# A change to a kernel

A Trainium2 kernel in raw Bass. Each change is traced through the code before it is run; then its result is given, and at the end why.

## The inputs

From the reference program:

~~~python
kernel_name = 'mk_adj_preln_d4_adj_256_12f801'
~~~

The reference program's inputs, by name, type and shape:

~~~text
x: float32 [32, 512, 256]
adj: int32 [32, 512, 512]
L0_gnn_gamma1: float32 [256]
L0_gnn_beta1: float32 [256]
L0_gnn_gamma2: float32 [256]
L0_gnn_beta2: float32 [256]
L0_gnn_W1: float32 [256, 1024]
L0_gnn_b1: float32 [1024]
L0_gnn_W2: float32 [1024, 256]
L0_gnn_b2: float32 [256]
L1_gnn_W: float32 [256, 256]
L1_gnn_a: float32 [128, 4]
L2_gnn_W_proj: float32 [256, 256]
L2_gnn_attn_src: float32 [4, 64]
L2_gnn_attn_dst: float32 [4, 64]
L3_gnn_Wq: float32 [256, 256]
L3_gnn_bq: float32 [256]
L3_gnn_Wk: float32 [256, 256]
L3_gnn_bk: float32 [256]
L3_gnn_Wv: float32 [256, 256]
L3_gnn_bv: float32 [256]
L3_gnn_Wo: float32 [256, 256]
L3_gnn_bo: float32 [256]
~~~

## The kernel

This version passes the check below. Parts that the changes do not touch are left out, as marked.

~~~python
from contextlib import ExitStack
import numpy as np
import concourse.bass as bass
from concourse import mybir
F32 = mybir.dt.float32
BF16 = mybir.dt.bfloat16
I32 = mybir.dt.int32
ALU = mybir.AluOpType
ACT = mybir.ActivationFunctionType
AX = mybir.AxisListType
N = 512
D = 256
NT = 4
NB = 32
NS = 3
# ... lines 16 to 37 left out
        self.sem, self.per = sem, per
    def at(self, b, i):
        return self.sem, b * self.per + i + 1
class Landing:
    def __init__(self, sems, per=1):
        self.sems, self.per = sems, per
    def of(self, b):
        return self.sems[b % NS]
    def at(self, b):
        return self.sems[b % NS], 16 * self.per * (b // NS + 1)
# ... lines 48 to 60 stand in the diff
    def __init__(self, nc, ctx, x_d, adj_d, w_d, t_d, out_d):
        self.t_d = t_d
        self.nc, self.x_d, self.adj_d, self.w_d, self.out_d = nc, x_d, adj_d, w_d, out_d
        def sb(name, shape, dt=F32):
            return ctx.enter_context(nc.sbuf_tensor(name, shape, dt))
        def ps(name, shape=(128, 512), dt=F32):
            return ctx.enter_context(nc.psum_tensor(name, list(shape), dt))
        def sem(name):
            return ctx.enter_context(nc.semaphore(name))
        self.W = sb("W", [128, NKEPT])
        self.PP = sb("PP", [128, 8, N])
# ... lines 72 to 77 stand in the diff
        self.onesb = sb("onesb", [128, 128], BF16)
        self.unit = sb("unit", [128, 2, 32])
# ... lines 80 to 86 stand in the diff
        self.reach = sb("reach", [128, 8])
        self.S = ps("S", (128, 4, 512))
        self.O = [ps(f"O{i}") for i in range(2)]
        self.M = [ps(f"M{i}") for i in range(2)]
        self.sets = []
        for k in range(NS):
            s = Set()
            s.x = sb(f"x{k}", [128, NT, D])
            s.mT = sb(f"mT{k}", [128, NT, N], BF16)
            s.m3 = sb(f"m3{k}", [128, NT, N], BF16)
            s.z = sb(f"z{k}", [128, NT, D])
            s.hT = sb(f"hT{k}", [128, 2, N])
            s.V = sb(f"V{k}", [128, NT, D])
            s.g = sb(f"g{k}", [128, 4, N])
            s.adj = s.g[:, :, :].bitcast(I32)
            s.mk = s.V[:, :, :].rearrange("p t d -> p (t d)").bitcast(BF16).rearrange("p (t n) -> p t n", t=NT)
            s.st = sb(f"st{k}", [128, NT, 6])
            s.mv = sb(f"mv{k}", [128, NT, 2])
            s.ve = sb(f"ve{k}", [128, NT])
# ... lines 106 to 119 stand in the diff
            s.OT, s.DT = [s.g[:, 0, :], s.g[:, 2, :]], s.g[:, 3, :]
            s.OT3, s.DT3 = [s.g[:, 0, :], s.g[:, 1, :]], s.g[:, 3, :]
            s.rb = s.z[:, :, :].rearrange("p t d -> p (t d)").rearrange("p (t h r) -> p t h r", t=NT, h=4)
            s.qT, s.kT = s.g[:, 0:2, :], s.g[:, 2:4, :]
            self.sets.append(s)
        self.la = Landing([sem(f"s_la{k}") for k in range(NS)])
        self.lx = Landing([sem(f"s_lx{k}") for k in range(NS)])
        self.lw = {L: Landing([sem(f"s_lw{L}{k}") for k in range(NS)]) for L in (1, 2)}
        self.lt = {L: Landing([sem(f"s_lt{L}{k}") for k in range(NS)]) for L in (1, 2)}
        self.so = Landing([sem(f"s_so{k}") for k in range(NS)])
        self.lm = [Landing([sem(f"s_lm{i}{k}") for k in range(NS)], NT) for i in range(2)]
        self.w_first, self.w_kept = sem("s_wfirst"), sem("s_wkept")
        self.consts, self.wx_ready = sem("s_consts"), sem("s_wx")
        self.bvo, self.b_ready, self.gsum, self.groot, self.reached = (
            sem("s_bvo"), sem("s_bias"), sem("s_gsum"), sem("s_groot"), sem("s_reached"))
        self.chain_v, self.chain_a, self.chain_p = sem("s_chain_dve"), sem("s_chain_act"), sem("s_chain_pool")
        def signal(name):
            per = SIGNALS[name]
# ... lines 138 to 155 stand in the diff
            part(self, b, *which)
    return of_batch
class Steps:
    def __init__(self, e, k):
        self.e, self.k = e, k
        self.seen = {}
        self.freed = {}
        self.count = 0
        self.start()
    def wait_ge(self, sem, n):
        if n > self.seen.get(id(sem), 0):
            self.e.wait_ge(sem, n)
            self.seen[id(sem)] = n
    def take(self, name, release):
        if name in self.freed:
            self.wait_ge(*self.freed[name])
        self.freed[name] = release
    def start(self): pass
    def load(self, b): pass
    def masks(self, b, which): pass
    def masks_t(self, b, which): pass
    def diag(self, b): pass
    def stat0(self, b, t): pass
    def rs(self, b, i): pass
    def nb(self, b, i): pass
    def ln0(self, b, t): pass
    def stat1(self, b, t): pass
    def ln1(self, b, t): pass
# ... lines 184 to 189 stand in the diff
    def resid0(self, b): pass
    def ln2(self, b, t): pass
    def zb(self, b): pass
    def lnz(self, b, L, t): pass
    def tt(self, b, L, kc): pass
    def w1(self, b, mm): pass
    def w2(self, b, t): pass
    def w2s(self, b, t): pass
    def pj(self, b, L, t): pass
    def gmax(self, b, L): pass
    def gprep(self, b, L): pass
    def gvals(self, b, L): pass
    def grow(self, b, L): pass
    def trow(self, b, L): pass
    def tbc(self, b, L): pass
    def gw(self, b, L, c): pass
    def gpv(self, b, L, c): pass
    def gout(self, b, L, pr): pass
    def qk(self, b, i): pass
    def vp(self, b, tp): pass
    def sq3(self, b, kk): pass
# ... lines 211 to 216 stand in the diff
    def rb3(self, b, pr): pass
    def wo(self, b, tp): pass
    def store(self, b): pass
    def end(self): pass
class Pe(Steps):
    def start(self):
        e, k = self.e, self.k
        self.wait_ge(k.w_kept, 16)
        for kc in range(2):
            m = e.matmul(k.M[0][:, 0:256], k.w("bvc")[:, kc:kc + 1].to_broadcast([128, 128]), k.wv("Wo")[:, kc, :],
# ... lines 227 to 230 left out
    def qt(self, b, q):
        e, k, s = self.e, self.k, self.k.sets[b % NS]
        self.wait_ge(k.consts, NCONST)
        self.wait_ge(*k.v0.at(b, 3))
        self.take(f"M{q}", k.qtc.at(b, q))
        for t in range(NT):
            m = e.transpose(k.M[q][:, 128 * t:128 * t + 128], s.V[:, t, 128 * q:128 * q + 128], k.ident[:, :])
        m.then_inc(k.qt.sem, 1)
    @step
    def sc0(self, b, c):
        e, k, s = self.e, self.k, self.k.sets[b % NS]
        q, jt = c // 4, c % 4
        self.wait_ge(*k.qtc.at(b, q))
        for pair in range(2):
            self.take(f"S{pair}", k.e0.at(b, 2 * c + pair))
        for h4 in range(4):
            h = s.hT[32 * h4:32 * h4 + 32, q, :]
            m = e.matmul(k.S[:, h4, :], h[:, 128 * jt:128 * jt + 128], h, start=True, stop=True)
            if h4 % 2:
                m.then_inc(k.sc0.sem, 1)
    @step
    def pv0(self, b, c):
        e, k, s = self.e, self.k, self.k.sets[b % NS]
        q, jt = c // 4, c % 4
# ... lines 255 to 269 stand in the diff
        M = k.M[t % 2]
        self.take(f"M{t % 2}", k.nrm[L].at(b, t))
        if L == 0:
            self.wait_ge(*k.oc0.at(b, 1))
            self.wait_ge(*k.od0.at(b, 0))
        else:
            self.wait_ge(*k.goc[L].at(b, 1))
            self.wait_ge(*k.god[L].at(b, 0))
        for q in range(2):
# ... lines 279 to 284 left out
        m.then_inc(k.b2r[L].sem, 1)
    @step
    def tt(self, b, L, kc):
        e, k, s = self.e, self.k, self.k.sets[b % NS]
        src = s.z if L else s.V
        self.take(f"M{kc}", k.hv[L].at(b, kc))
        for t in range(NT):
            if L:
                self.wait_ge(*k.zr[L].at(b, t))
            else:
                self.wait_ge(*k.y0.at(b, t))
            m = e.transpose(k.M[kc][:, 128 * t:128 * t + 128], src[:, t, 128 * kc:128 * kc + 128], k.ident[:, :])
        m.then_inc(k.tt[L].sem, 1)
    @step
    def w1(self, b, mm):
        e, k, s = self.e, self.k, self.k.sets[b % NS]
        self.wait_ge(*k.hv[0].at(b, 1))
        self.take(f"M{mm % 2}", k.gelu.at(b, mm))
# ... lines 303 to 305 left out
        m.then_inc(k.w1.sem, 1)
    @step
    def w2(self, b, t):
        e, k = self.e, self.k
        w2 = k.w("W2").rearrange("p (c n) -> p c n", c=8)
        self.take(f"M{t % 2}", k.w2a.at(b, t))
        self.wait_ge(k.b_ready, 2)
        e.matmul(k.M[t % 2][:, 0:256], k.onesb[:, :], k.bias["b2"][:, :], start=True, stop=False)
        for kk in range(8):
            self.wait_ge(*k.gelu.at(b, kk))
            m = e.matmul(k.M[t % 2][:, 0:256], k.H[:, kk, 128 * t:128 * t + 128], w2[:, kk, :],
                         start=False, stop=(kk == 7))
        m.then_inc(k.w2.sem, 1)
    @step
    def pj(self, b, L, t):
        e, k, s = self.e, self.k, self.k.sets[b % NS]
        self.wait_ge(*k.hv[L].at(b, 1))
        self.wait_ge(k.wx_ready, 8)
        self.take(f"M{t % 2}", k.pjs[L].at(b, t))
# ... lines 325 to 327 left out
        m.then_inc(k.pj[L].sem, 1)
    @step
    def grow(self, b, L):
        e, k, s = self.e, self.k, self.k.sets[b % NS]
        self.wait_ge(k.consts, NCONST)
        self.wait_ge(*k.gtc[L].at(b, 0))
        self.take("M0", k.spc[L].at(b, 0))
        e.transpose(k.M[0][0:16, 0:128], s.tcg[:, 0, :, :].rearrange("p h t -> p (h t)"),
                    k.ident[:, :]).then_inc(k.srt[L].sem, 1)
    @step
    def gpv(self, b, L, c):
        e, k, s = self.e, self.k, self.k.sets[b % NS]
        pr, jp = c // 2, c % 2
        p = k.PG[jp]
        if jp == 0:
            self.take("O0", k.goc[L].at(b, pr))
        if c == 0:
            self.take("O1", k.god[L].at(b, 0))
        self.wait_ge(*k.gv[L].at(b, 0))
        for u in range(4):
            jt, hh = 2 * jp + u // 2, 2 * pr + u % 2
            self.wait_ge(*k.gm[L].at(b, 4 * c + u))
            for v in range(2):
                r = 64 * (u % 2) + 32 * v
                e.matmul(k.O[0][r:r + 32, :], s.V[:, jt, 64 * hh + 32 * v:64 * hh + 32 * v + 32], p[:, u, :],
# ... lines 353 to 359 stand in the diff
        e, k, s = self.e, self.k, self.k.sets[b % NS]
        mm = i % 2
        self.wait_ge(*k.hv[3].at(b, 1))
        self.take(f"M{mm}", k.qka.at(b, i))
        for kc in range(2):
            m = e.matmul(k.M[mm][:, :], k.wv("Wk" if i > 1 else "Wq")[:, kc, 128 * mm:128 * mm + 128], s.hT[:, kc, :],
                         start=(kc == 0), stop=(kc == 1))
        m.then_inc(k.qk.sem, 1)
    @step
    def vp(self, b, tp):
        e, k, s = self.e, self.k, self.k.sets[b % NS]
        self.wait_ge(*k.hv[3].at(b, 1))
        self.take(f"M{tp}", k.vva.at(b, tp))
        for t in (2 * tp, 2 * tp + 1):
            for kc in range(2):
                m = e.matmul(k.M[tp][:, 256 * (t % 2):256 * (t % 2) + 256], s.hT[:, kc, 128 * t:128 * t + 128],
                             k.wv("Wv")[:, kc, :], start=(kc == 0), stop=(kc == 1))
# ... lines 377 to 387 stand in the diff
        pr, jp = c // 2, c % 2
        self.wait_ge(*k.qka.at(b, 3))
        for ju in range(2):
            jt = 2 * jp + ju
            self.take(f"S{ju}", k.e3.at(b, 2 * c + ju))
            for h in range(2):
                r = 64 * h
                m = e.matmul(k.S[:, 2 * ju + h, :], s.kT[r:r + 64, pr, 128 * jt:128 * jt + 128], s.qT[r:r + 64, pr, :],
                             start=True, stop=True)
            m.then_inc(k.sc3.sem, 1)
    @step
    def pv3(self, b, c):
        e, k, s = self.e, self.k, self.k.sets[b % NS]
        pr, jp = c // 2, c % 2
        p = k.P[jp]
# ... lines 403 to 419 stand in the diff
        self.take("M0", k.r3.at(b, 0))
        self.wait_ge(*k.od3.at(b, 0))
        for t in range(NT):
            m = e.matmul(k.M[0][:, 4 * t:4 * t + 4], s.DT3[:, 128 * t:128 * t + 128],
                         k.e4[:, :, :].rearrange("p a b -> p (a b)"), start=True, stop=True)
        m.then_inc(k.den3.sem, 1)
    @step
    def rb3(self, b, pr):
        e, k, s = self.e, self.k, self.k.sets[b % NS]
        self.take(f"M{1 - pr}", k.o3.at(b, pr))
        self.wait_ge(*k.rbc.at(b, 0))
# ... lines 431 to 433 left out
        m.then_inc(k.rb3.sem, 1)
    @step
    def wo(self, b, tp):
        e, k, s = self.e, self.k, self.k.sets[b % NS]
        self.wait_ge(*k.o3.at(b, 1))
        self.take(f"M{tp}", k.woa.at(b, tp))
        self.wait_ge(k.b_ready, 2)
        for t in (2 * tp, 2 * tp + 1):
            e.matmul(k.M[tp][:, 256 * (t % 2):256 * (t % 2) + 256], k.onesb[:, :], k.bias["bo"][:, :],
# ... lines 443 to 446 left out
        m.then_inc(k.wo.sem, 1)
class Act(Steps):
# ... lines 449 to 451 left out
    def ln0(self, b, t):
        e, k, s = self.e, self.k, self.k.sets[b % NS]
        self.wait_ge(*k.nb[0].at(b, 0))
        if b >= NS:
            self.wait_ge(*k.woa.at(b - NS, 1))
        e.activation(s.z[:, t, :], s.x[:, t, :], ACT.Relu, bias=s.nb[:, t:t + 1],
                     scale=s.rs[:, t:t + 1]).then_inc(k.z0.sem, 1)
    @step
    def ln1(self, b, t):
        e, k, s = self.e, self.k, self.k.sets[b % NS]
        self.wait_ge(*k.nb[1].at(b, 0))
        self.wait_ge(*k.lm[1].at(b))
        e.activation(s.V[:, t, :], s.z[:, t, :], ACT.Identity, bias=s.nb[:, t:t + 1],
                     scale=s.rs[:, t:t + 1]).then_inc(k.v0.sem, 1)
    @step
    def qt(self, b, q):
        e, k, s = self.e, self.k, self.k.sets[b % NS]
        self.wait_ge(*k.qt.at(b, q))
        if b >= NS:
            self.wait_ge(*k.wo.at(b - NS, 1))
        e.activation(s.hT[:, q, :], k.M[q][:, :], ACT.Identity, bias=k.w("be1c")[:, q:q + 1],
                     scale=k.w("g1c")[:, q:q + 1]).then_inc(k.qtc.sem, 1)
    @step
    def sc0(self, b, c):
# ... lines 476 to 481 stand in the diff
            e.activation(p[:, 2 * pair:2 * pair + 2, :], k.S[:, 2 * pair:2 * pair + 2, :], ACT.Exp,
                         bias=k.reach[:, 7:8], scale=SC0).then_inc(k.e0.sem, 1)
    @step
    def out0(self, b, q):
        e, k, s = self.e, self.k, self.k.sets[b % NS]
        self.wait_ge(*k.pv0.at(b, 4 * q + 3))
# ... lines 488 to 493 stand in the diff
        e, k, s = self.e, self.k, self.k.sets[b % NS]
        self.wait_ge(*k.nb[2].at(b, 0))
        e.activation(s.V[:, t, :], s.z[:, t, :], ACT.Identity, bias=s.nb[:, t:t + 1],
                     scale=s.rs[:, t:t + 1]).then_inc(k.y0.sem, 1)
    @step
    def lnz(self, b, L, t):
        e, k, s = self.e, self.k, self.k.sets[b % NS]
        self.wait_ge(*k.nb[2 + L].at(b, 0))
        e.activation(s.z[:, t, :], s.x[:, t, :], ACT.Relu, bias=s.nb[:, t:t + 1],
                     scale=s.rs[:, t:t + 1]).then_inc(k.zr[L].sem, 1)
    @step
    def tt(self, b, L, kc):
        e, k, s = self.e, self.k, self.k.sets[b % NS]
        self.wait_ge(*k.tt[L].at(b, kc))
        if L:
            e.copy(s.hT[:, kc, :], k.M[kc][:, :]).then_inc(k.hv[L].sem, 1)
        else:
            e.activation(s.hT[:, kc, :], k.M[kc][:, :], ACT.Identity, bias=k.w("be2")[:, kc:kc + 1],
                         scale=k.w("g2")[:, kc:kc + 1]).then_inc(k.hv[L].sem, 1)
    @step
    def w1(self, b, mm):
        e, k = self.e, self.k
        self.wait_ge(*k.w1.at(b, mm))
        if b >= 1:
            self.wait_ge(*k.w2.at(b - 1, 3))
        e.activation(k.H[:, mm, :], k.M[mm % 2][:, :], ACT.Gelu,
                     bias=k.w("b1")[:, mm:mm + 1]).then_inc(k.gelu.sem, 1)
    @step
    def pj(self, b, L, t):
        e, k, s = self.e, self.k, self.k.sets[b % NS]
        self.wait_ge(*k.pj[L].at(b, t))
        e.copy(s.V[:, t, :], k.M[t % 2][:, 0:256]).then_inc(k.pjc[L].sem, 1)
    @step
    def gprep(self, b, L):
# ... lines 528 to 536 stand in the diff
    def grow(self, b, L):
        e, k, s = self.e, self.k, self.k.sets[b % NS]
        self.wait_ge(*k.srt[L].at(b, 0))
        if b >= NS:
            self.wait_ge(*k.lw[2].at(b - NS))
        if L == 2:
            self.wait_ge(*k.lw[1].at(b))
        e.copy(s.tr[:, :], k.M[0][0:16, 0:128]).then_inc(k.spc[L].sem, 1)
    @step
    def gout(self, b, L, pr):
        e, k, s = self.e, self.k, self.k.sets[b % NS]
        self.wait_ge(*k.gpv[L].at(b, 2 * pr + 1))
        e.copy(s.OT[pr], k.O[0][:, :]).then_inc(k.goc[L].sem, 1)
        if pr:
            e.copy(s.DT, k.O[1][:, :]).then_inc(k.god[L].sem, 1)
    @step
    def qk(self, b, i):
        e, k, s = self.e, self.k, self.k.sets[b % NS]
        mm = i % 2
        self.wait_ge(*k.qk.at(b, i))
        e.activation((s.kT if i > 1 else s.qT)[:, mm, :], k.M[mm][:, :], ACT.Identity,
                     bias=k.w("bk" if i > 1 else "bq")[:, mm:mm + 1]).then_inc(k.qka.sem, 1)
    @step
    def vp(self, b, tp):
        e, k, s = self.e, self.k, self.k.sets[b % NS]
        self.wait_ge(*k.vp.at(b, tp))
        e.copy(s.V[:, 2 * tp:2 * tp + 2, :], k.M[tp][:, :].rearrange("p (t d) -> p t d", t=2)).then_inc(k.vva.sem, 1)
    @step
# ... lines 565 to 578 stand in the diff
            e.activation(p[:, 2 * ju:2 * ju + 2, :], k.S[:, 2 * ju:2 * ju + 2, :], ACT.Exp, bias=s.sh[:, 2 + pr:3 + pr],
                         scale=SC3).then_inc(k.e3.sem, 1)
    @step
    def out3(self, b, pr):
        e, k, s = self.e, self.k, self.k.sets[b % NS]
# ... lines 584 to 589 stand in the diff
        e, k, s = self.e, self.k, self.k.sets[b % NS]
        self.wait_ge(*k.r3.at(b, 0))
        e.copy(s.rb, s.rd[:, :, :, None].to_broadcast([128, NT, 4, 64])).then_inc(k.rbc.sem, 1)
class Dve(Steps):
    def chained(self, ins):
        ins.then_inc(self.k.chain_v, 1)
        self.count += 1
        return self.k.chain_v, self.count
    def start(self):
# ... lines 599 to 601 left out
        for L, (gw, a_s, a_d) in {1: ("GW1", "as1", "ad1"), 2: ("GW2", "as2", "ad2")}.items():
            e.tensor_copy(k.wx[L][:, :, 0:256], k.wv(gw))
            for cc in range(2):
                for i, av in enumerate((a_s, a_d)):
                    z = self.chained(e.tensor_tensor(k.wtmp, k.w(gw)[:, 256 * cc:256 * cc + 256], k.w(av), ALU.mult))
                    self.wait_ge(*z)
                    r = e.tensor_reduce(k.wx[L][:, cc, 256 + 4 * i:260 + 4 * i],
                                        k.wtmp.rearrange("p (h d) -> p h d", h=4), AX.X, ALU.add)
# ... lines 610 to 612 left out
        self.wait_ge(k.consts, NCONST)
        self.wait_ge(k.bvo, 1)
        self.part("b2", k.w("b2"))
        c = self.chained(e.tensor_tensor(k.wtmp, k.w("bo"), k.M[0][:, 0:256], ALU.add))
        self.wait_ge(*c)
        self.part("bo", k.wtmp)
        for i, name in enumerate(("g1", "be1r")):
# ... lines 620 to 622 left out
            c = self.chained(e.tensor_reduce(k.reach[:, i:i + 1], k.wtmp, AX.X, ALU.add if i else ALU.max))
            self.wait_ge(*c)
        e.tensor_scalar(k.reach[:, 2:4], k.reach[:, 0:2], 1e-30, None, ALU.add).then_inc(k.gsum, 1)
# ... lines 626 to 628 left out
        c = self.chained(e.scalar_tensor_tensor(out=k.reach[:, 6:7], in0=k.reach[:, 2:3], scalar=float(np.sqrt(D)),
                                                in1=k.reach[:, 3:4], op0=ALU.mult, op1=ALU.add))
# ... lines 631 to 633 left out
        c = self.chained(e.tensor_scalar(k.reach[:, 1:2], k.reach[:, 0:1], SC0, -ROOM, ALU.mult, ALU.add))
# ... lines 635 to 648 left out
    def stats(self, s, src, t, i):
# ... lines 650 to 653 left out
        if t == NT - 1:
            r.then_inc(k.stat[i].sem, 1)
    @step
    def masks(self, b, which):
# ... lines 658 to 661 left out
        elif b >= NS:
            self.wait_ge(*k.pv3.at(b - NS, 3))
        e.tensor_scalar(s.mk[:, :, :], s.adj, 0.0, None, ALU.not_equal if which else ALU.is_gt).then_inc(k.mk.sem, 1)
    @step
    def diag(self, b):
        e, k, s = self.e, self.k, self.k.sets[b % NS]
        self.wait_ge(k.consts, NCONST)
        self.wait_ge(*k.lm[1].at(b))
        for jt in range(NT):
            d = s.m3[:, jt, 128 * jt:128 * jt + 128]
            r = e.tensor_tensor(d, d, k.identb[:, :], ALU.max)
        r.then_inc(k.diag.sem, 1)
# ... lines 674 to 679 left out
    def nb(self, b, i):
        e, k, s = self.e, self.k, self.k.sets[b % NS]
        if i == 1:
            self.wait_ge(*k.z0.at(b, 3))
        self.wait_ge(*k.rs[i].at(b, 0))
        e.scalar_tensor_tensor(out=s.nb[:, :], in0=s.mv[:, :, 0], scalar=-1.0, in1=s.rs[:, :], op0=ALU.mult,
                               op1=ALU.mult).then_inc(k.nb[i].sem, 1)
    @step
    def stat1(self, b, t):
        k, s = self.k, self.k.sets[b % NS]
        self.wait_ge(*k.z0.at(b, t))
        self.stats(s, s.z, t, 1)
    @step
    def sc0(self, b, c):
        e, k, s = self.e, self.k, self.k.sets[b % NS]
        p, jt = k.P[c % 2], c % 4
        self.wait_ge(*k.lm[0].at(b))
        for pair in range(2):
            self.wait_ge(*k.e0.at(b, 2 * c + pair))
# ... lines 699 to 704 stand in the diff
        hd = 64 if L else 32
        heads = D // hd
        self.wait_ge(*k.b2r[L].at(b, t))
        if L:
            c = self.chained(e.reciprocal(s.ri[:, t, 0:4], M[:, 256:260]))
        else:
            den = M[:, 256:384].rearrange("p (h r) -> p r h", r=32)[:, 0:2, :]
            c = self.chained(e.reciprocal(s.ri[:, t, :].rearrange("p (q h) -> p q h", q=2), den))
        self.wait_ge(*c)
        e.tensor_tensor(s.V[:, t, :].rearrange("p (h d) -> p h d", d=hd),
                        M[:, 0:256].rearrange("p (h d) -> p h d", d=hd),
                        s.ri[:, t, 0:heads, None].to_broadcast([128, heads, hd]), ALU.mult).then_inc(k.nrm[L].sem, 1)
    @step
    def fin(self, b, L, t):
        e, k, s = self.e, self.k, self.k.sets[b % NS]
        src = s.x if L else s.z
        if not L:
            self.wait_ge(*k.zb.at(b, 0))
        self.wait_ge(*k.nrm[L].at(b, t))
        e.tensor_tensor(src[:, t, :], src[:, t, :], s.V[:, t, :], ALU.add).then_inc(k.add[L].sem, 1)
        self.wait_ge(*k.add[L].at(b, t))
        self.stats(s, src, t, 3 + L if L else 2)
    @step
    def zb(self, b):
        e, k, s = self.e, self.k, self.k.sets[b % NS]
        self.wait_ge(k.w_kept, 16)
        self.wait_ge(*k.v0.at(b, 3))
        e.tensor_tensor(s.z[:, :, :], s.z[:, :, :], k.w("be1")[:, None, :].to_broadcast([128, NT, D]),
                        ALU.add).then_inc(k.zb.sem, 1)
    @step
    def resid0(self, b):
        e, k, s = self.e, self.k, self.k.sets[b % NS]
        self.wait_ge(*k.add[0].at(b, 3))
        e.tensor_tensor(s.x[:, :, :], s.x[:, :, :], s.z[:, :, :], ALU.add).then_inc(k.xx.sem, 1)
    @step
    def gvals(self, b, L):
        e, k, s = self.e, self.k, self.k.sets[b % NS]
        self.wait_ge(*k.gtc[L].at(b, 0))
        self.wait_ge(*k.pjc[L].at(b, 3))
        v = s.V[:, :, :].rearrange("p t (h d) -> p t h d", d=64)
        g = s.tcg[:, 2, :, :].rearrange("p h t -> p t h")
        e.tensor_tensor(v, v, g[:, :, :, None].to_broadcast([128, NT, 4, 64]),
                        ALU.mult).then_inc(k.gv[L].sem, 1)
    @step
    def w2(self, b, t):
        e, k, s = self.e, self.k, self.k.sets[b % NS]
        self.wait_ge(*k.w2.at(b, t))
        self.wait_ge(*k.xx.at(b, 0))
        e.tensor_tensor(s.x[:, t, :], s.x[:, t, :], k.M[t % 2][:, 0:256], ALU.add).then_inc(k.w2a.sem, 1)
    @step
    def w2s(self, b, t):
        k, s = self.k, self.k.sets[b % NS]
        self.wait_ge(*k.w2a.at(b, t))
        self.stats(s, s.x, t, 3)
    @step
    def pj(self, b, L, t):
        e, k, s = self.e, self.k, self.k.sets[b % NS]
        self.wait_ge(*k.pjc[L].at(b, t))
        e.tensor_copy(s.stt[:, t, :], k.M[t % 2][:, 256:264]).then_inc(k.pjs[L].sem, 1)
    @step
    def gmax(self, b, L):
        e, k, s = self.e, self.k, self.k.sets[b % NS]
        self.wait_ge(*k.pjs[L].at(b, 3))
        e.tensor_reduce(s.mx[:, 0:4], s.stt[:, :, 4:8].rearrange("p t h -> p h t"), AX.X,
                        ALU.max).then_inc(k.gmx[L].sem, 1)
    @step
    def gprep(self, b, L):
        e, k, s = self.e, self.k, self.k.sets[b % NS]
        self.wait_ge(*k.parg[L].at(b, 0))
        top = s.amx[:, 0:4, None].to_broadcast([128, 4, NT])
        e.tensor_tensor(s.tu[:, 0, :, :], s.stt[:, :, 0:4].rearrange("p t h -> p h t"), top, ALU.add)
# ... lines 776 to 779 left out
        e.tensor_scalar(s.ex[:, 2, :, :], s.tu[:, 1, :, :], -1.0, LOW, ALU.mult, ALU.max).then_inc(k.gex[L].sem, 1)
    @step
    def gw(self, b, L, c):
        e, k, s = self.e, self.k, self.k.sets[b % NS]
        pr, jp = c // 2, c % 2
        p = k.PG[jp]
        self.take(f"PG{jp}", k.gpv[L].at(b, c))
        self.wait_ge(*k.gtc[L].at(b, 0))
        self.wait_ge(*k.lm[0].at(b))
        self.wait_ge(*k.lt[L].at(b))
        for u in range(4):
            jt, hh = 2 * jp + u // 2, 2 * pr + u % 2
            e.scalar_tensor_tensor(out=p[:, u, :], in0=s.T[hh], scalar=s.tcg[:, 1, hh, jt:jt + 1], in1=s.mT[:, jt, :],
                                   op0=ALU.max, op1=ALU.mult).then_inc(k.gm[L].sem, 1)
    @step
    def sq3(self, b, kk):
        e, k, s = self.e, self.k, self.k.sets[b % NS]
        for pr in range(2):
            self.wait_ge(*k.sqm.at(b, 2 * kk + pr))
            e.tensor_reduce(s.mx[:, 2 * kk + pr:2 * kk + pr + 1], k.M[pr][:, :], AX.X, ALU.max).then_inc(k.mx3.sem, 1)
    @step
    def sh3(self, b):
        e, k, s = self.e, self.k, self.k.sets[b % NS]
        self.wait_ge(*k.mx3.at(b, 3))
        c = self.chained(e.tensor_tensor(s.sh[:, 0:2], s.mx[:, 0:2], s.mx[:, 2:4], ALU.add))
        self.wait_ge(*c)
        c = self.chained(e.tensor_scalar(s.sh[:, 4:6], s.sh[:, 0:2], SC3 / 2, -ROOM, ALU.mult, ALU.add))
        self.wait_ge(*c)
        e.tensor_scalar(s.sh[:, 2:4], s.sh[:, 4:6], 0.0, -1.0, ALU.max, ALU.mult).then_inc(k.sh3.sem, 1)
    @step
    def sc3(self, b, c):
        e, k, s = self.e, self.k, self.k.sets[b % NS]
        jp = c % 2
        p = k.P[jp]
        self.wait_ge(*k.diag.at(b, 0))
        for ju in range(2):
            jt = 2 * jp + ju
# ... lines 817 to 822 stand in the diff
        self.wait_ge(*k.den3.at(b, 0))
        e.reciprocal(s.rd[:, :, :], k.M[0][:, 0:16].rearrange("p (t h) -> p t h", t=NT)).then_inc(k.r3.sem, 1)
    @step
    def rb3(self, b, pr):
        e, k, s = self.e, self.k, self.k.sets[b % NS]
        self.wait_ge(*k.rb3.at(b, pr))
        e.tensor_tensor(s.hT[:, pr, :], s.OT3[pr], k.M[1 - pr][:, :], ALU.mult).then_inc(k.o3.sem, 1)
    @step
    def wo(self, b, tp):
        e, k, s = self.e, self.k, self.k.sets[b % NS]
        self.wait_ge(*k.wo.at(b, tp))
        xx = s.x[:, 2 * tp:2 * tp + 2, :]
        e.scalar_tensor_tensor(out=xx, in0=k.M[tp][:, :].rearrange("p (t d) -> p t d", t=2), scalar=0.0, in1=xx, op0=ALU.max, op1=ALU.add).then_inc(k.woa.sem, 1)
class Pool(Steps):
# ... lines 837 to 840 left out
    def start(self):
        e, k = self.e, self.k
        z = self.chained(e.memset(k.ident[:, :], 0.0))
        zb = self.chained(e.memset(k.identb[:, :], 0.0))
        z4 = self.chained(e.memset(k.e4[:, :, :], 0.0))
        zu = self.chained(e.memset(k.unit[:, :, :], 0.0))
        self.wait_ge(*z)
        e.affine_select(out=k.ident[:, :], in_=k.ident[:, :], compare_op=ALU.not_equal, fill=1.0, base=0,
                        pattern=[[-1, 128]], channel_multiplier=1).then_inc(k.consts, 1)
        self.wait_ge(*zb)
        e.affine_select(out=k.identb[:, :], in_=k.identb[:, :], compare_op=ALU.not_equal, fill=1.0, base=0,
                        pattern=[[-1, 128]], channel_multiplier=1).then_inc(k.consts, 1)
        self.wait_ge(*z4)
        for par in range(2):
            i = e.affine_select(out=k.e4[:, :, :], in_=k.e4[:, :, :], compare_op=ALU.not_equal, fill=1.0,
                                base=-64 * par, pattern=[[-1, 2], [-32, 2]], channel_multiplier=1)
            if not par:
                self.wait_ge(*self.chained(i))
        i.then_inc(k.consts, 1)
        self.wait_ge(*zu)
        for q in range(2):
            i = e.memset(k.unit[:, q, q:q + 1], 1.0)
# ... lines 863 to 870 stand in the diff
        self.wait_ge(k.consts, NCONST)
        e.tensor_tensor(k.reach[:, 4:6], k.reach[:, 2:4], k.nhalf[:, 0:2], ALU.pow).then_inc(k.groot, 1)
    @step
    def rs(self, b, i):
        e, k, s = self.e, self.k, self.k.sets[b % NS]
        self.wait_ge(k.consts, NCONST)
        self.wait_ge(*k.stat[i].at(b, 0))
        c = self.chained(e.tensor_scalar(s.ve[:, :], s.mv[:, :, 1], EPS, None, ALU.add))
        self.wait_ge(*c)
        e.tensor_tensor(s.rs[:, :], s.ve[:, :], k.nhalf[:, :], ALU.pow).then_inc(k.rs[i].sem, 1)
    @step
    def gmax(self, b, L):
        e, k, s = self.e, self.k, self.k.sets[b % NS]
        self.wait_ge(*k.gmx[L].at(b, 0))
        e.partition_all_reduce(s.amx[:, 0:4], s.mx[:, 0:4], 128, bass.bass_isa.ReduceOp.max).then_inc(k.parg[L].sem, 1)
class Sp(Steps):
# ... lines 887 to 891 left out
    def load(self, b):
        e, k, s = self.e, self.k, self.k.sets[b % NS]
        if b >= NS:
            self.wait_ge(*k.o3.at(b - NS, 1))
# ... lines 896 to 900 left out
    def masks_t(self, b, which):
        e, k, s = self.e, self.k, self.k.sets[b % NS]
        self.wait_ge(*k.mk.at(b, which))
        if b >= NS:
            self.wait_ge(*(k.m3.at(b - NS, 7) if which else k.gm[2].at(b - NS, 15)))
        dst = s.m3 if which else s.mT
        for t in range(NT):
            e.dma_start_transpose(dst[:, :, 128 * t:128 * t + 128], s.mk[:, t, :]).then_inc(k.lm[which].of(b), 16)
    @step
    def trow(self, b, L):
        e, k, s = self.e, self.k, self.k.sets[b % NS]
        self.wait_ge(*k.spc[L].at(b, 0))
        if b >= NS:
            self.wait_ge(*k.lt[L].at(b - NS))
        e.dma_start(k.t_d[b % NS, L].rearrange("h (t i) -> (h t) i", t=NT), s.tr[:, :]).then_inc(k.lw[L].of(b), 16)
    @step
    def tbc(self, b, L):
# ... lines 918 to 920 left out
        e.dma_start(s.g[:, :, :].rearrange("p h i -> p (h i)"),
                    row[None, :].to_broadcast([128, 4 * N])).then_inc(k.lt[L].of(b), 16)
    @step
    def store(self, b):
        e, k, s = self.e, self.k, self.k.sets[b % NS]
        self.wait_ge(*k.woa.at(b, 1))
# ... lines 927 to 930 left out
def program(do):
    for it in range(-1, NB + 2):
        a, p, r = it, it - 1, it - 2
        A = P = R = F = True
        if A:
            do.sc0(a, 0)
        for t in range(NT):
            if R:
                do.b2r(r, 2, t)
                do.fin(r, 2, t)
            if P:
                do.b2r(p, 1, t)
                do.fin(p, 1, t)
        if R:
            do.rs(r, 5)
        if P:
# ... lines 947 to 952 stand in the diff
            for t in range(NT):
                do.lnz(r, 3, t)
        if P:
            do.nb(p, 4)
            for t in range(NT):
                do.lnz(p, 2, t)
        if R:
            do.tt(r, 3, 0)
            do.tt(r, 3, 1)
# ... lines 962 to 967 stand in the diff
        if R:
            do.qk(r, 0)
# ... lines 970 to 975 stand in the diff
                do.pj(p, 2, t)
            do.gmax(p, 2)
# ... lines 978 to 983 stand in the diff
            do.qk(r, 3)
        if P:
            do.gprep(p, 2)
            do.gvals(p, 2)
            do.grow(p, 2)
            do.trow(p, 2)
# ... lines 990 to 995 stand in the diff
            do.sq3(r, 1)
# ... lines 997 to 1013 stand in the diff
                do.fin(a, 0, t)
            do.rs(a, 2)
# ... lines 1016 to 1021 stand in the diff
            for t in range(NT):
# ... lines 1023 to 1037 stand in the diff
        if R:
            do.out3(r, 1)
        for c in range(4):
            if P:
                do.gw(p, 2, c)
            if A:
                do.w2(a, c)
                do.w2s(a, c)
            if P and c:
                do.gpv(p, 2, c - 1)
                if c == 2:
                    do.gout(p, 2, 0)
        if A:
            do.rs(a, 3)
        if P:
            do.gpv(p, 2, 3)
            do.gout(p, 2, 1)
        if R:
            do.den3(r)
            do.spread3(r)
            do.rb3(r, 0)
            do.rb3(r, 1)
            do.wo(r, 0)
            do.wo(r, 1)
# ... lines 1062 to 1065 left out
        if A:
            do.nb(a, 3)
            for t in range(NT):
                do.lnz(a, 1, t)
            do.tt(a, 1, 0)
            do.tt(a, 1, 1)
# ... lines 1072 to 1074 left out
        if A:
            for t in range(NT):
                do.pj(a, 1, t)
            do.gmax(a, 1)
        if F:
# ... lines 1080 to 1082 left out
            do.rs(a + 1, 0)
# ... lines 1084 to 1089 left out
        if F:
            do.nb(a + 1, 0)
            for t in range(NT):
                do.ln0(a + 1, t)
            do.diag(a + 1)
        if A:
            do.gw(a, 1, 0)
        if F:
            for t in range(NT):
                do.stat1(a + 1, t)
            do.rs(a + 1, 1)
        if A:
            do.gw(a, 1, 1)
            do.gpv(a, 1, 0)
        if F:
            do.nb(a + 1, 1)
            for t in range(NT):
                do.ln1(a + 1, t)
            do.zb(a + 1)
        if A:
            do.gw(a, 1, 2)
            do.gpv(a, 1, 1)
            do.gout(a, 1, 0)
        if F:
            do.qt(a + 1, 0)
        if A:
            do.gw(a, 1, 3)
            do.gpv(a, 1, 2)
        if F:
            do.qt(a + 1, 1)
        if A:
            do.gpv(a, 1, 3)
# ... lines 1122 to 1164 left out
def kernel(**inputs):
# ... lines 1166 to 1168 left out
    x_d = nc.dram_tensor("x_in", (NB, N, D), F32, kind="ExternalInput").ap()
    a_d = nc.dram_tensor("adj_in", (NB, N, N), I32, kind="ExternalInput").ap()
    w_d = nc.dram_tensor("w_in", (128, NCOL), F32, kind="ExternalInput").ap()
    o_d = nc.dram_tensor("out_0", (NB, N, D), F32, kind="ExternalOutput").ap()
    t_d = nc.dram_tensor("t_rows", (NS, 3, 4, N), F32, kind="Internal").ap()
# ... lines 1174 to 1178 left out
~~~

## The check

Each version is built for the chip and then run in the instruction-level simulator with its race detector on. The run must end, and the outputs must be finite and agree with the reference within bounds. A version can fail by a data race, a semaphore race, a deadlock, NaN or inf, wrong values, a read of memory that it has not written, or a refusal by the build. The simulator fills memory that was never written with NaN and refuses most reads of bytes that still belong to an earlier tile. The race detector takes semaphore waits and drains, with what follows from them, as order. Queue order serves between TensorE's matmuls and transposes, except in the row-tile case below; on another engine it does not order a compute instruction's write after an earlier compute instruction's read, whatever the distance. It also counts as data races, when nothing orders them, two engines on one PSUM bank and 32-partition quadrant, reads included; two matmuls from different row tiles of one tiling mode into one bank and quadrant; and two Pool instructions in which different Q7 cores both read or both write the same 16 partitions, the cores being counted from each operand's start partition. A wait on an engine's compute instruction covers its earlier compute instructions. Most reads of SBUF or PSUM bytes last written under another tensor's name are refused, padding included.

## Change 1, to the kernel above

~~~diff
--- before.py
+++ after.py
@@ -48,13 +48,13 @@
 class Set:
     pass
 SIGNALS = dict(
-    mk=2, diag=1, nb=(1, 0, 6), zb=1, m0=16, add=(4, 0, 3), nrm=(4, 0, 3), w2a=4, xx=1,
+    mk=2, diag=1, nb=(1, 0, 6), zb=1, m0=16, qa=8, qa3=4, add=(4, 0, 3), nrm=(4, 0, 3), w2a=4, xx=1,
     pjs=(4, 1, 3), gmx=(1, 1, 3), gex=(1, 1, 3), gv=(1, 1, 3), gm=(16, 1, 3), mx3=4, sh3=1,
     m3=8, r3=1, o3=2, woa=2, stat=(1, 0, 6),
     z0=4, v0=4, sqa=2, qtc=2, e0=16, oc0=2, od0=1, y0=4, zr=(4, 1, 4), hv=(2, 0, 4), gelu=8, pjc=(4, 1, 3), gtc=(1, 1, 3),
     spc=(1, 1, 3), goc=(2, 1, 3), god=(1, 1, 3), qka=4, vva=2, e3=8, oc3=2, od3=1, rbc=1,
-    qt=2, sc0=16, pv0=8, b2r=(4, 0, 3), tt=(2, 0, 4), w1=8, w2=4, pj=(4, 1, 3), srt=(1, 1, 3), gpv=(4, 1, 3), qk=4,
-    vp=2, sqm=4, sc3=8, pv3=4, den3=1, rb3=2, wo=2,
+    qt=2, sc0=16, pv0=8, dn0=4, b2r=(4, 0, 3), tt=(2, 0, 4), w1=8, w2=4, pj=(4, 1, 3), srt=(1, 1, 3), gpv=(4, 1, 3), qk=4,
+    vp=2, sqm=4, sc3=8, pv3=4, dn3=2, den3=1, rb3=2, wo=2,
     rs=(1, 0, 6), parg=(1, 1, 3),
 )
 class Kernel:
@@ -72,6 +72,8 @@
         self.Gf = self.PP[:, :, :].rearrange("p m n -> p (m n)")
         self.P = [self.PP[:, 0:4, :], self.PP[:, 4:8, :]]
         self.PG = [sb(f"PG{i}", [128, 4, N]) for i in range(2)]
+        self.Q = sb("Q", [128, 4, N])
+        self.Gp = [sb(f"Gp{i}", [128, NT, 4, 32]) for i in range(2)]
         self.H = sb("H", [128, 8, N])
         self.ident = sb("ident", [128, 128])
         self.identb = sb("identb", [128, 128], BF16)
@@ -80,7 +82,6 @@
         self.nhalf = sb("nhalf", [128, 4])
         self.e4 = sb("e4", [128, 2, 2])
         self.wx = {1: sb("wx1", [128, 2, 264]), 2: sb("wx2", [128, 2, 264])}
-        self.sq = sb("sq", [128, 2, N], BF16)
         self.wtmp = self.Gf[:, NFIRST:NFIRST + 256]
         self.hi, self.mid = (self.Gf[:, NFIRST + 256 + 128 * i:NFIRST + 384 + 128 * i].bitcast(BF16) for i in range(2))
         self.bias = {"b2": sb("b2s", [128, D], BF16), "bo": sb("bos", [128, D], BF16)}
@@ -106,14 +107,14 @@
             s.rs = sb(f"rs{k}", [128, NT])
             s.nb = sb(f"nb{k}", [128, NT])
             s.stt = sb(f"stt{k}", [128, NT, 8])
-            s.tr = sb(f"tr{k}", [16, 128])
+            s.tr = s.z[0:16, 0, 0:128]
+            s.sq = s.z[:, 0:2, :].rearrange("p t d -> p (t d)").bitcast(BF16).rearrange("p (c n) -> p c n", c=2)
             s.mx = sb(f"mx{k}", [128, 4])
             s.amx = sb(f"amx{k}", [128, 4])
             s.sh = sb(f"sh{k}", [128, 8])
             s.tu = sb(f"tu{k}", [128, 2, 4, NT])
             s.ex = sb(f"ex{k}", [128, 3, 4, NT])
             s.tcg = sb(f"tcg{k}", [128, 3, 4, NT])
-            s.Gp = sb(f"Gp{k}", [128, NT, 4, 32])
             s.rd = sb(f"rd{k}", [128, NT, 4])
             s.ri = sb(f"ri{k}", [128, NT, 8])
             s.T = [s.g[:, h, :] for h in range(4)]
@@ -138,18 +139,19 @@
             if isinstance(per, int):
                 return Signal(sem(f"s_{name}"), per)
             return {i: Signal(sem(f"s_{name}_{i}"), per[0]) for i in range(per[1], per[2])}
-        (self.mk, self.diag, self.nb, self.zb, self.m0, self.add, self.nrm, self.w2a, self.xx, self.pjs, self.gmx,
-         self.gex, self.gv, self.gm, self.mx3, self.sh3, self.m3, self.r3, self.o3, self.woa, self.stat, self.z0,
-         self.v0, self.sqa, self.qtc, self.e0, self.oc0, self.od0, self.y0, self.zr, self.hv, self.gelu, self.pjc,
-         self.gtc, self.spc, self.goc, self.god, self.qka, self.vva, self.e3, self.oc3, self.od3, self.rbc,
-         self.qt, self.sc0, self.pv0, self.b2r, self.tt, self.w1, self.w2, self.pj, self.srt, self.gpv, self.qk,
-         self.vp, self.sqm, self.sc3, self.pv3, self.den3, self.rb3, self.wo, self.rs, self.parg) = [signal(name) for name in SIGNALS]
+        (self.mk, self.diag, self.nb, self.zb, self.m0, self.qa, self.qa3, self.add, self.nrm, self.w2a, self.xx,
+         self.pjs, self.gmx, self.gex, self.gv, self.gm, self.mx3, self.sh3, self.m3, self.r3, self.o3, self.woa,
+         self.stat, self.z0, self.v0, self.sqa, self.qtc, self.e0, self.oc0, self.od0, self.y0, self.zr, self.hv,
+         self.gelu, self.pjc, self.gtc, self.spc, self.goc, self.god, self.qka, self.vva, self.e3, self.oc3,
+         self.od3, self.rbc, self.qt, self.sc0, self.pv0, self.dn0, self.b2r, self.tt, self.w1, self.w2, self.pj,
+         self.srt, self.gpv, self.qk, self.vp, self.sqm, self.sc3, self.pv3, self.dn3, self.den3, self.rb3,
+         self.wo, self.rs, self.parg) = [signal(name) for name in SIGNALS]
     def w(self, name):
         a, n = COL[name]
         return self.Gf[:, a:a + n] if (name, n) in FIRST else self.W[:, a:a + n]
     def wv(self, name):
         return self.w(name).rearrange("p (c n) -> p c n", c=2)
-NCONST = 11
+NCONST = 10
 def step(part):
     def of_batch(self, b, *which):
         if 0 <= b < NB:
@@ -184,6 +186,8 @@
     def qt(self, b, q): pass
     def sc0(self, b, c): pass
     def pv0(self, b, c): pass
+    def pa0(self, b, i): pass
+    def dn0(self, b, i): pass
     def out0(self, b, q): pass
     def b2r(self, b, L, t): pass
     def fin(self, b, L, t): pass
@@ -211,6 +215,8 @@
     def sh3(self, b): pass
     def sc3(self, b, c): pass
     def pv3(self, b, c): pass
+    def pa3(self, b, c): pass
+    def dn3(self, b, pr): pass
     def out3(self, b, pr): pass
     def den3(self, b): pass
     def spread3(self, b): pass
@@ -255,15 +261,21 @@
         p = k.P[c % 2]
         if jt == 0:
             self.take("O0", k.oc0.at(b, q))
-        if c == 0:
+        for h4 in range(4):
+            self.wait_ge(*k.m0.at(b, 2 * c + h4 // 2))
+            m = e.matmul(k.O[0][32 * h4:32 * h4 + 32, :], s.V[:, jt, 128 * q + 32 * h4:128 * q + 32 * h4 + 32],
+                         p[:, h4, :], start=(jt == 0), stop=(jt == NT - 1))
+        m.then_inc(k.pv0.sem, 1)
+    @step
+    def dn0(self, b, i):
+        e, k = self.e, self.k
+        if i == 0:
             self.take("O1", k.od0.at(b, 0))
         for h4 in range(4):
-            self.wait_ge(*k.m0.at(b, 2 * c + h4 // 2))
-            e.matmul(k.O[0][32 * h4:32 * h4 + 32, :], s.V[:, jt, 128 * q + 32 * h4:128 * q + 32 * h4 + 32],
-                     p[:, h4, :], start=(jt == 0), stop=(jt == NT - 1))
-        for h4 in range(4):
-            m = e.matmul(k.O[1][32 * h4:32 * h4 + 32, :], k.unit[:, q, :], p[:, h4, :], start=(c == 0), stop=(c == 7))
-        m.then_inc(k.pv0.sem, 1)
+            self.wait_ge(*k.qa.at(b, 2 * i + h4 // 2))
+            m = e.matmul(k.O[1][32 * h4:32 * h4 + 32, :], k.unit[:, i // 2, :], k.Q[:, h4, :],
+                         start=(i == 0), stop=(i == 3))
+        m.then_inc(k.dn0.sem, 1)
     @step
     def b2r(self, b, L, t):
         e, k, s = self.e, self.k, self.k.sets[b % NS]
@@ -353,7 +365,7 @@
                          start=(jt == 0), stop=(jt == NT - 1))
         for u in range(4):
             jt, hh = 2 * jp + u // 2, 2 * pr + u % 2
-            m = e.matmul(k.O[1][32 * u:32 * u + 32, :], s.Gp[:, jt, hh, :], p[:, u, :], start=(c == 0), stop=(c == 3))
+            m = e.matmul(k.O[1][32 * u:32 * u + 32, :], k.Gp[b % 2][:, jt, hh, :], p[:, u, :], start=(c == 0), stop=(c == 3))
         m.then_inc(k.gpv[L].sem, 1)
     @step
     def qk(self, b, i):
@@ -377,11 +389,11 @@
         m.then_inc(k.vp.sem, 1)
     @step
     def sq3(self, b, kk):
-        e, k = self.e, self.k
+        e, k, s = self.e, self.k, self.k.sets[b % NS]
         self.wait_ge(*k.sqa.at(b, kk))
         for pr in range(2):
             self.take(f"M{pr}", k.mx3.at(b, 2 * kk + pr))
-            e.matmul(k.M[pr][:, :], k.onesb[:, :], k.sq[:, pr, :], start=True, stop=True).then_inc(k.sqm.sem, 1)
+            e.matmul(k.M[pr][:, :], k.onesb[:, :], s.sq[:, pr, :], start=True, stop=True).then_inc(k.sqm.sem, 1)
     @step
     def sc3(self, b, c):
         e, k, s = self.e, self.k, self.k.sets[b % NS]
@@ -403,17 +415,22 @@
         self.wait_ge(*k.vva.at(b, 1))
         if jp == 0:
             self.take("O0", k.oc3.at(b, pr))
-        if c == 0:
-            self.take("O1", k.od3.at(b, 0))
         for ju in range(2):
             jt = 2 * jp + ju
             self.wait_ge(*k.m3.at(b, 2 * c + ju))
             for h in range(2):
-                e.matmul(k.O[0][64 * h:64 * h + 64, :], s.V[:, jt, 128 * pr + 64 * h:128 * pr + 64 * h + 64],
-                         p[:, 2 * ju + h, :], start=(jt == 0), stop=(jt == NT - 1))
+                m = e.matmul(k.O[0][64 * h:64 * h + 64, :], s.V[:, jt, 128 * pr + 64 * h:128 * pr + 64 * h + 64],
+                             p[:, 2 * ju + h, :], start=(jt == 0), stop=(jt == NT - 1))
+        m.then_inc(k.pv3.sem, 1)
+    @step
+    def dn3(self, b, pr):
+        e, k = self.e, self.k
+        if pr == 0:
+            self.take("O1", k.od3.at(b, 0))
         for u in range(4):
-            m = e.matmul(k.O[1][32 * u:32 * u + 32, :], k.unit[:, pr, :], p[:, u, :], start=(c == 0), stop=(c == 3))
-        m.then_inc(k.pv3.sem, 1)
+            self.wait_ge(*k.qa3.at(b, 2 * pr + u // 2))
+            m = e.matmul(k.O[1][32 * u:32 * u + 32, :], k.unit[:, pr, :], k.Q[:, u, :], start=(pr == 0), stop=(pr == 1))
+        m.then_inc(k.dn3.sem, 1)
     @step
     def den3(self, b):
         e, k, s = self.e, self.k, self.k.sets[b % NS]
@@ -476,6 +493,7 @@
         e, k, s = self.e, self.k, self.k.sets[b % NS]
         p = k.P[c % 2]
         self.take(f"P{c % 2}", k.pv0.at(b, c))
+        self.take(f"P{c % 2} added", k.qa.at(b, 2 * (c // 2) + 1))
         self.wait_ge(k.reached, 1)
         for pair in range(2):
             self.wait_ge(*k.sc0.at(b, 2 * c + pair))
@@ -488,6 +506,7 @@
         self.wait_ge(*k.mk.at(b, 1))
         e.activation(s.OT[q], k.O[0][:, :], ACT.Copy, scale=k.w("g1c")[:, q:q + 1]).then_inc(k.oc0.sem, 1)
         if q:
+            self.wait_ge(*k.dn0.at(b, 3))
             e.copy(s.DT, k.O[1][:, :]).then_inc(k.od0.sem, 1)
     @step
     def ln2(self, b, t):
@@ -528,9 +547,11 @@
         e, k, s = self.e, self.k, self.k.sets[b % NS]
         self.wait_ge(k.consts, NCONST)
         self.wait_ge(*k.gex[L].at(b, 0))
+        if L == 1 and b >= 2:
+            self.wait_ge(*k.gpv[2].at(b - 2, 3))
         e.activation(s.tcg[:, :, :, :], s.ex[:, :, :, :], ACT.Exp)
         for pr in range(2):
-            i = e.activation(s.Gp[:, :, 2 * pr:2 * pr + 2, pr].rearrange("p t h -> p h t"),
+            i = e.activation(k.Gp[b % 2][:, :, 2 * pr:2 * pr + 2, pr].rearrange("p t h -> p h t"),
                              s.ex[:, 2, 2 * pr:2 * pr + 2, :], ACT.Exp)
         i.then_inc(k.gtc[L].sem, 1)
     @step
@@ -565,14 +586,16 @@
     def sq3(self, b, kk):
         e, k, s = self.e, self.k, self.k.sets[b % NS]
         self.wait_ge(*k.qka.at(b, 2 * kk + 1))
-        self.take("sq", k.sqm.at(b, 2 * kk + 1))
-        e.activation(k.sq[:, :, :], s.kT if kk else s.qT, ACT.Square).then_inc(k.sqa.sem, 1)
+        if kk:
+            self.wait_ge(*k.sqm.at(b, 1))
+        e.activation(s.sq, s.kT if kk else s.qT, ACT.Square).then_inc(k.sqa.sem, 1)
     @step
     def sc3(self, b, c):
         e, k, s = self.e, self.k, self.k.sets[b % NS]
         pr, jp = c // 2, c % 2
         p = k.P[jp]
         self.take(f"P{jp}", k.pv3.at(b, c))
+        self.take(f"P{jp} added", k.qa3.at(b, c))
         self.wait_ge(*k.sh3.at(b, 0))
         for ju in range(2):
             self.wait_ge(*k.sc3.at(b, 2 * c + ju))
@@ -584,6 +607,7 @@
         self.wait_ge(*k.pv3.at(b, 2 * pr + 1))
         e.copy(s.OT3[pr], k.O[0][:, :]).then_inc(k.oc3.sem, 1)
         if pr:
+            self.wait_ge(*k.dn3.at(b, 1))
             e.copy(s.DT3, k.O[1][:, :]).then_inc(k.od3.sem, 1)
     @step
     def spread3(self, b):
@@ -699,6 +723,14 @@
             e.tensor_tensor(p[:, 2 * pair:2 * pair + 2, :], p[:, 2 * pair:2 * pair + 2, :],
                             s.mT[:, jt:jt + 1, :].to_broadcast([128, 2, N]), ALU.mult).then_inc(k.m0.sem, 1)
     @step
+    def pa0(self, b, i):
+        e, k = self.e, self.k
+        self.take("Q", k.dn0.at(b, i))
+        for pair in range(2):
+            self.wait_ge(*k.m0.at(b, 4 * i + 2 + pair))
+            u = slice(2 * pair, 2 * pair + 2)
+            e.tensor_tensor(k.Q[:, u, :], k.P[0][:, u, :], k.P[1][:, u, :], ALU.add).then_inc(k.qa.sem, 1)
+    @step
     def b2r(self, b, L, t):
         e, k, s = self.e, self.k, self.k.sets[b % NS]
         M = k.M[t % 2]
@@ -817,6 +849,15 @@
             self.wait_ge(*k.e3.at(b, 2 * c + ju))
             e.tensor_tensor(p[:, 2 * ju:2 * ju + 2, :], p[:, 2 * ju:2 * ju + 2, :],
                             s.m3[:, jt:jt + 1, :].to_broadcast([128, 2, N]), ALU.mult).then_inc(k.m3.sem, 1)
+    @step
+    def pa3(self, b, c):
+        e, k = self.e, self.k
+        pr, jp = c // 2, c % 2
+        p = k.P[jp]
+        if jp == 0:
+            self.take("Q", k.dn3.at(b, pr))
+        self.wait_ge(*k.m3.at(b, 2 * c + 1))
+        e.tensor_tensor(k.Q[:, 2 * jp:2 * jp + 2, :], p[:, 0:2, :], p[:, 2:4, :], ALU.add).then_inc(k.qa3.sem, 1)
     @step
     def den3(self, b):
         e, k, s = self.e, self.k, self.k.sets[b % NS]
@@ -863,8 +904,8 @@
         i.then_inc(k.consts, 1)
         e.memset(k.onesb[:, :], 1.0).then_inc(k.consts, 1)
         e.memset(k.nhalf[:, :], -0.5).then_inc(k.consts, 1)
-        for s in k.sets:
-            e.memset(s.Gp[:, :, :, :], 0.0).then_inc(k.consts, 1)
+        for gp in k.Gp:
+            e.memset(gp[:, :, :, :], 0.0).then_inc(k.consts, 1)
         for out in k.bias.values():
             e.memset(out[:, :], 0.0).then_inc(k.consts, 1)
         self.wait_ge(k.gsum, 1)
@@ -947,6 +988,7 @@
             do.rs(p, 4)
         if A:
             do.sc0(a, 1)
+            do.pa0(a, 0)
             do.pv0(a, 0)
         if R:
             do.nb(r, 5)
@@ -962,6 +1004,7 @@
         if A:
             do.sc0(a, 2)
             do.pv0(a, 1)
+            do.dn0(a, 0)
         if P:
             do.tt(p, 2, 0)
             do.tt(p, 2, 1)
@@ -970,6 +1013,7 @@
             do.qk(r, 1)
         if A:
             do.sc0(a, 3)
+            do.pa0(a, 1)
             do.pv0(a, 2)
         if P:
             for t in range(NT):
@@ -978,6 +1022,7 @@
         if A:
             do.sc0(a, 4)
             do.pv0(a, 3)
+            do.dn0(a, 1)
             do.out0(a, 0)
         if R:
             do.qk(r, 2)
@@ -990,6 +1035,7 @@
             do.tbc(p, 2)
         if A:
             do.sc0(a, 5)
+            do.pa0(a, 2)
             do.pv0(a, 4)
         if R:
             do.sq3(r, 0)
@@ -997,17 +1043,21 @@
         if A:
             do.sc0(a, 6)
             do.pv0(a, 5)
+            do.dn0(a, 2)
         if R:
             do.vp(r, 0)
             do.vp(r, 1)
             do.sh3(r)
         if A:
             do.sc0(a, 7)
+            do.pa0(a, 3)
             do.pv0(a, 6)
             do.pv0(a, 7)
+            do.dn0(a, 3)
             do.out0(a, 1)
         if R:
             do.sc3(r, 0)
+            do.pa3(r, 0)
         if A:
             for t in range(NT):
                 do.b2r(a, 0, t)
@@ -1016,6 +1066,7 @@
             do.resid0(a)
         if R:
             do.sc3(r, 1)
+            do.pa3(r, 1)
             do.pv3(r, 0)
         if A:
             do.nb(a, 2)
@@ -1023,15 +1074,19 @@
                 do.ln2(a, t)
         if R:
             do.sc3(r, 2)
+            do.pa3(r, 2)
             do.pv3(r, 1)
+            do.dn3(r, 0)
             do.out3(r, 0)
         if A:
             do.tt(a, 0, 0)
             do.tt(a, 0, 1)
         if R:
             do.sc3(r, 3)
+            do.pa3(r, 3)
             do.pv3(r, 2)
             do.pv3(r, 3)
+            do.dn3(r, 1)
         if A:
             for mm in range(8):
                 do.w1(a, mm)
~~~

### Trace

1. Hunks in order.
 - SIGNALS gains qa=8, qa3=4, dn0=4, dn3=2.
 - New buffers are Q `[128,4,N]` and two shared Gp. The shared sq, the per-set tr and the per-set Gp go.
 - `s.tr` and `s.sq` become views of `s.z`.
 - The signal tuple is rewritten and NCONST goes 11 to 10.
 - PE: pv0 and pv3 lose their O[1] matmuls; dn0 and dn3 do them from Q. gpv reads `k.Gp[b % 2]`, sq3 reads `s.sq`.
 - ACT: extra takes "P0/P1 added", waits on dn0 and dn3 in out0 and out3, a gpv[2] wait in gprep, a new wait in sq3.
 - DVE: pa0 and pa3 fill Q.
 - Pool: memsets of two Gp.
 - program(): pa0, dn0, pa3, dn3 inserted.

2. Names and counts. The tuple order against the SIGNALS order: `mk, diag, nb, zb, m0, qa, qa3, add ...`, `pv0, dn0, b2r`, `pv3, dn3, den3`, ending in `rs, parg`. They agree one for one. Signals come to about 110 semaphores, plus about 40 others, under the 256 on the core, of which some are reserved. Constants: ident, identb, e4, unit, onesb, nhalf make 6, two Gp make 8, two bias make 10. NCONST = 10 matches.

3. Space per partition: +8192 (Q) + 4096 (Gp) - 6144 - 2048 - 1536 = +2560 bytes. The printed tensors sum to about 169,600 bytes without W. NKEPT is left out, so no exact total can be formed; the growth is small.

4. Does pa0 add the right data? `wait_ge(*k.m0.at(b, 4 * i + 2 + pair))`: for i=0, indices 2 and 3 belong to c=1; c=0's 0 and 1 are lower counts of the same DVE sequence. For i=3, indices 14 and 15 belong to c=7. Q[h4] = P0[h4] + P1[h4], c = 2i and c = 2i+1 of the same q = i//2, and dn0 uses `k.unit[:, i // 2, :]`. The four additions i=0..3 cover eight c, start at i=0 and stop at i=3. Rows 32*h4+q are what b2r read before. The value is the same sum.

5. pa3's layout. Slot 2*ju+h of P[jp] is folded to Q[2*jp+h]. dn3 puts it on row 32*(2*jp+h)+pr. The e4 pattern sets ones at p = 64*par + 32*b + a in column (a,b), so a is pr, b is h, and par is summed. Formerly par was ju with jp accumulated; now par is jp with ju folded. Each total covers the same four tiles.

6. Can ACT overwrite P while DVE still adds? sc0 at c takes "P{c%2} added", whose release was left by c-2: `qa.at(b, 2 * (c // 2) + 1)`. For c=2 this is qa index 1, the last add of pa0(0); for c=7 it is index 5, from pa0(2). sc3(r,0) follows sc0(a,6) on that key and waits qa index 7; sc3(r,2) waits qa3 index 0. The next sc0(a,0) waits qa3 index 2, and sc0(a,1) index 3. PE reads stay under the pv0 and pv3 takes. DVE's in-place multiply comes behind e0 or e3, hence behind those same takes.

7. Can DVE overwrite Q before PE reads it? pa0(i+1) takes the release dn0(i). pa3(0) takes dn0(a,3). pa3(1) writes slots 2:4 after that wait on the same queue. pa3(2) takes dn3(b,0), pa3(3) follows it, and the next pa0(0) takes dn3(b,1). PE waits `qa.at(b, 2 * i + h4 // 2)` and `qa3.at(b, 2 * pr + u // 2)`, which are exactly the halves read.

8. Deadlock: pa3(r,2) stands before dn3(r,0) in program(), yet waits for it. On PE, what precedes dn3(0) is sc3(r,2), needing e3 of c=0 and 1, and pv3(r,1), needing m3 indices 2 and 3. dn3(0) itself needs qa3 indices 0 and 1 from pa3(0) and pa3(1). All of those DVE steps come before pa3(2). ACT's sc3(2) needs pv3(0) and qa3 index 0, also earlier. Thus no cycle arises there. For pa0(1), dn0(0) stands earlier in program order, behind pv0(1), whose m0 is earlier too.

9. Bank O[1]. PE order is dn0(a,0..3), dn3(r,0), dn3(r,1), gpv(p,2,*), gpv(a,1,*). Takes at dn0 i=0, dn3 pr=0 and gpv c=0 wait god, od0 and od3 in turn. ACT reads O[1] only after `dn0.at(b, 3)` or `dn3.at(b, 1)`. oc0 and oc3 read O[0] while PE may write O[1]; these are different banks. DT3 overwrites g[:,3], last read as kT by PE sc3(3), which precedes dn3(1) on PE.

10. The removed wait of the shared sq. kk=0 writes z rows 0:2 of its own set; their last readers are the tt(3) transposes, which ACT's tt step waited for. kk=1 waits `sqm.at(b, 1)`, both kk=0 matmuls. The rb write in spread3 waits r3, after den3, after all sqm matmuls on PE. The view holds 512 fp32 = 1024 bf16 = 2 x N, and all names are z.

11. `s.tr` in z. grow(b,L) writes z[0:16] after srt; PE's earlier tt(L) reads were awaited by ACT. The trow DMA reads it. Does lnz(b, L+1) overwrite during that read? tbc reads the row that trow wrote; its wait is in left-out lines 918 to 920. With that dependency, lt[L] is awaited by DVE gw, then gm, gpv, goc/god, b2r, nrm, fin, stat, rs and nb[3+L] lead to ACT's lnz. For L=2 the same chain ends before lnz(b,3). resid0's DVE read of z precedes nb[3] on DVE, hence lnz(b,1).

12. Shared Gp. Batch b uses buffer b%2 for L=1 in iteration b and L=2 in iteration b+1; batch b+2 returns with L=1. `if L == 1 and b >= 2: self.wait_ge(*k.gpv[2].at(b - 2, 3))` covers this. For L=2 the L=1 readers end at gpv[1](b,3), awaited by ACT gout before the chain to gprep(b,2). Columns other than pr keep the Pool zeros. PE sees the new Gp through gtc, then gv.

13. Legality. pa0 and pa3 are fp32 SBUF adds, both inputs starting at partition 0, so the Trainium skill's hang condition for inputs in different quadrants does not arise. dn0 and dn3 use K=128 and 32 output partitions per column tile in one bank. The skill allows different column tiles of one bank, each with its own quadrant's flags. No row tiles are mixed.

14. Weighing. No fault was found in the printed lines. The riskiest access is lnz writing z over the bytes that the trow DMA reads, closed by `self.wait_ge(*k.lt[L].at(b))` in gw together with the row dependency of tbc. Next is pa3(2) waiting on dn3(0), closed by PE's order. The forecast is a pass.

Verdict before the run: it passes the check (chance of passing: 87 in 100).

### Result

The version passed the check.

## Why change 1 passed

A near version deadlocked:

~~~text
DeadlockException: Deadlock detected!
simulate(): machine quiescent with 41 timeline(s) still parked — deadlock:
  core 0 I-19843: parked on SemWait { wait: SyncWait { sync_type: semaphore, id: 149, ant_name: Some("s_qa"), wait_mode: sem_ge_imm, wait_value: Some(2), wait_reg: None }, receive_overhead_ns: 4 }
  core 0 I-26500: parked on SemWait { wait: SyncWait { sync_type: semaphore, id: 185, ant_name: Some("s_e0"), wait_mode: sem_ge_imm, wait_value: Some(5), wait_reg: None }, receive_overhead_ns: 7 }
[cut]
~~~

From that version to this one:

~~~diff
--- before.py
+++ after.py
@@ -989,4 +989,5 @@
         if A:
             do.sc0(a, 1)
+            do.pa0(a, 0)
             do.pv0(a, 0)
         if R:
@@ -1003,5 +1004,4 @@
         if A:
             do.sc0(a, 2)
-            do.pa0(a, 0)
             do.pv0(a, 1)
             do.dn0(a, 0)
@@ -1014,4 +1014,5 @@
         if A:
             do.sc0(a, 3)
+            do.pa0(a, 1)
             do.pv0(a, 2)
         if P:
@@ -1021,5 +1022,4 @@
         if A:
             do.sc0(a, 4)
-            do.pa0(a, 1)
             do.pv0(a, 3)
             do.dn0(a, 1)
@@ -1036,4 +1036,5 @@
         if A:
             do.sc0(a, 5)
+            do.pa0(a, 2)
             do.pv0(a, 4)
         if R:
@@ -1042,5 +1043,4 @@
         if A:
             do.sc0(a, 6)
-            do.pa0(a, 2)
             do.pv0(a, 5)
             do.dn0(a, 2)
@@ -1051,6 +1051,6 @@
         if A:
             do.sc0(a, 7)
+            do.pa0(a, 3)
             do.pv0(a, 6)
-            do.pa0(a, 3)
             do.pv0(a, 7)
             do.dn0(a, 3)
@@ -1058,4 +1058,5 @@
         if R:
             do.sc3(r, 0)
+            do.pa3(r, 0)
         if A:
             for t in range(NT):
@@ -1066,5 +1067,5 @@
         if R:
             do.sc3(r, 1)
-            do.pa3(r, 0)
+            do.pa3(r, 1)
             do.pv3(r, 0)
         if A:
@@ -1074,5 +1075,5 @@
         if R:
             do.sc3(r, 2)
-            do.pa3(r, 1)
+            do.pa3(r, 2)
             do.pv3(r, 1)
             do.dn3(r, 0)
@@ -1083,7 +1084,6 @@
         if R:
             do.sc3(r, 3)
-            do.pa3(r, 2)
+            do.pa3(r, 3)
             do.pv3(r, 2)
-            do.pa3(r, 3)
             do.pv3(r, 3)
             do.dn3(r, 1)
~~~

The place that could most easily have broken is the new take in ACT's `sc0`, `self.take(f"P{c % 2} added", k.qa.at(b, 2 * (c // 2) + 1))`. The take left by c=0 makes ACT's `sc0(a, 2)` wait until `pa0(a, 0)` has added both halves.

DVE issues its steps in the order of `program`. Its own `sc0(a, 2)` first waits for `k.e0.at(b, 2 * c + pair)`, which ACT raises only after that take.

The near version put `do.pa0(a, 0)` after `do.sc0(a, 2)`. For b=0, ACT then waits for `s_qa` >= 2 and DVE waits for `s_e0` >= 5 (index 2*2+0, plus 1), while the add that would raise `s_qa` stands behind DVE's wait. The message prints both values: I-19843 is likely the ACT wait and I-26500 the DVE wait.

This version places `do.pa0(a, 0)` directly after `do.sc0(a, 1)`, so the add needs only `m0` of c=1 and earlier work. `pa0(a, 1)` and `pa0(a, 2)` likewise move ahead of `sc0(a, 4)` and `sc0(a, 6)`, whose takes need them. The same cycle at those later places was not run.

The deciding rule comes from the code, namely its waits and per-engine order, and the message confirms it.

On a chip. No chip run of this version is shown, and a pass in the simulator leaves that open.

The trace in hindsight. The forecast was right. Steps 6 and 8 carry it in part. Step 6 lists the correct release for each P buffer, qa index 1 for c=2 and index 5 for c=7. Step 8 tests `pa3(2)` against `dn3(0)` and `pa0(1)` against `dn0(0)`. Neither asks whether DVE reaches `pa0(0)` before it blocks on `e0` of c=2, which is the cycle the near version hit, and step 14 ranks other accesses as riskiest. One sentence of step 9 is too narrow: ACT's `gout` also reads O[1], after `gpv[L].at(b, 2 * pr + 1)`, and not only after `dn0` or `dn3`; nothing in the forecast turns on it. Step 11 rests on the left-out lines of `tbc`, and step 3 forms no total because NKEPT is not printed. The pass settles the doubt about space, and in the simulator those about `s.tr` in `s.z` and about the shared Gp.

To carry over. When a new wait makes one engine hold a buffer until another engine's added step has run, check that this step stands in the second engine's queue before any instruction that waits for what the first engine produces after that wait.
